# A change to a kernel

A Trainium2 kernel in raw Bass. Each change is traced through the code before it is run; then its result is given, and at the end why.

## The inputs

From the reference program:

~~~python
kernel_name = 'mk_macaron_d1_jaxref_r4_0ed17a'
~~~

The reference program's inputs, by name, type and shape:

~~~text
L0_attn_x: float32 [4, 1024, 512]
L0_attn_W_in: float32 [2048, 512]
L0_attn_conv_w: float32 [1024, 4]
L0_attn_conv_b: float32 [1024]
L0_attn_Wx: float32 [160, 1024]
L0_attn_dt_ln_w: float32 [128]
L0_attn_b_ln_w: float32 [16]
L0_attn_c_ln_w: float32 [16]
L0_attn_Wdt: float32 [1024, 128]
L0_attn_dt_bias: float32 [1024]
L0_attn_A: float32 [1024, 16]
L0_attn_D: float32 [1024]
L0_attn_Wout: float32 [512, 1024]
L0_ffn_gate_w: float32 [1408, 512]
L0_ffn_up_w: float32 [1408, 512]
L0_ffn_down_w: float32 [512, 1408]
L0_ffn_gate_s: float32 [1408]
L0_ffn_up_s: float32 [1408]
L0_ffn_down_s: float32 [512]
~~~

## The kernel

This version passes the check below. Parts that the changes do not touch are left out, as marked.

~~~python
from contextlib import ExitStack
import numpy as np
import concourse.bass as bass
from concourse import mybir
P = 128
TC = 512
NCH = 8
H = 512
NI = 8
N = 16
J = 11
# ... lines 12 to 17 stand in the diff
F32 = mybir.dt.float32
F32R = mybir.dt.float32r
ALU = mybir.AluOpType
ACT = mybir.ActivationFunctionType
# ... lines 22 to 36 stand in the diff
        self.n = 0
# ... lines 38 to 68 stand in the diff
            ins.then_inc(sem[0].handle, sem[1])
def macaron(nc, x_in, wp_in, wx_in, wdt_in, const_in, lnw_in, ident_in, out):
    ctx = ExitStack()
    with ctx:
        def sb(name, shape, dt=F32):
            return ctx.enter_context(nc.sbuf_tensor(name, shape, dt))
        def counter(name):
            return Counter(ctx.enter_context(nc.semaphore(name)))
        def dram(name, shape, dt=F32):
            return nc.dram_tensor(name, shape, dt).ap()
        wsp = dram("wsp", [NPIECE, P, 2, 512])
        xn_d = [dram(f"xn{s}_d", [NCH * TC, H]) for s in range(3)]
        x2_d = dram("x2_d", [NCH * TC, H])
# ... lines 82 to 87 stand in the diff
        y_d = dram("y_d", [NCH * TC, NI * P])
        wring = sb("wring", [P, SLOTS, 2, 512], F32R)
        wxs = sb("wxs", [P, 2, NI, R + 2 * N], F32R)
        wdts = sb("wdts", [P, 2, NI * P], F32R)
        xnb = sb("xnb", [P, 4, H])
        xT = sb("xT", [P, 2, 4, TC], F32R)
        act = sb("act", [P, 2, J, TC], F32R)
        th = sb("th", [P, 2, TC])
# ... lines 96 to 102 stand in the diff
        bn = sb("bn", [P, 4, 32])
        bT = sb("bT", [P, P])
        st = sb("st", [P, 4, 6])
        mv = sb("mv", [P, 4, 2])
        ve = sb("ve", [P, 4])
        rs = sb("rs", [P, 4])
        mhalf = sb("mhalf", [P, 12])
        hsave = sb("hsave", [P, NI, 4])
        cst = sb("cst", [P, NCONST])
# ... lines 112 to 120 stand in the diff
        cT = sb("cT", [P, 2, 4, N])
# ... lines 122 to 138 stand in the diff
        H_GS, H_US, H_DS, H_CW, H_CB = 0, 11, 22, 26, 58
        hc = lambda i: csh[:, i:i + 1]
# ... lines 141 to 190 stand in the diff
                ring_pos[0] += 1
                s = k % SLOTS
                ring_tok[k] = M.dma(l_w[s], wring[:, s, :, :].bitcast(F32), wsp[plan[k]], t_slot_free[s],
                                    piece_ready[plan[k]])
        def piece(n):
            k = ring_pos[1]
            assert plan[k] == n, (k, plan[k], n)
            while ring_pos[0] < min(k + SLOTS, len(plan)):
                if ring_pos[0] >= SLOTS and ring_pos[0] - SLOTS >= k:
                    break
                ring_load()
            ring_pos[1] += 1
            return k % SLOTS, ring_tok[k]
        def release(slot, tok):
            t_slot_free[slot] = tok
        bank_n = [0]
        bank_free = [(), ()]
        def bank():
            b = bank_n[0] % 2
# ... lines 210 to 216 stand in the diff
                for k in range(nk):
# ... lines 218 to 239 stand in the diff
            return free.get(name, ())
        def split(b_or_src, hi, lo, t_src, hi_eng="act", lo_eng="dve", waits=()):
            t_hi = M.op(hi_eng, lambda e: e.activation(hi, b_or_src, ACT.Copy), t_src, *waits)
            t_lo = M.op(lo_eng, lambda e: e.tensor_tensor(lo, b_or_src, hi, ALU.subtract), t_hi)
            return t_hi, t_lo
# ... lines 245 to 247 left out
        def make_xT(t_in):
            toks = []
            for k in range(4):
# ... lines 251 to 253 left out
                t_hi, t_lo = split(pm[b][:, :], xT[:, 0, k, :], xT[:, 1, k, :], t, waits=freed("xT"))
                bank_free[b] = (t_hi, t_lo)
                toks += [t_hi, t_lo]
            free["xnb"] = (t,)
            return tuple(toks[-2:])
# ... lines 259 to 275 stand in the diff
            t = M.dma(l_x, tb[:, 4:8, :], x_in[c * TC:(c + 1) * TC, :].rearrange("(t p) h -> p t h", p=P),
                      *freed("tb4"))
            for tt in range(4):
                t_mv = stats(tt, t)
            free["tb4"] = ()
            normalise(0, c, t_mv)
        def tail(nk, first_piece, scale, t_act, x_src, x_dst, s, c, last_out=False):
# ... lines 283 to 286 left out
            for ht in range(4):
# ... lines 288 to 290 left out
                for kk in kp:
                    slot, t_w = piece(n_piece)
                    n_piece += 1
                    for pw, px in PARTS:
                        for k in range(kk):
                            i += 1
                            f = lambda e, b=b, pw=pw, px=px, k=k, base=base, slot=slot, first=(i == 1), end=(i == done_mm): e.matmul(
                                pm[b][:, :], wring[:, slot, pw, k * P:(k + 1) * P], act[:, px, base + k, :],
# ... lines 299 to 309 stand in the diff
                    fn = lambda e, ht=ht, b=b: e.activation(tb[:, ht, :], pm[b][:, :], ACT.Copy, scale=scale)
                else:
                    fn = lambda e, ht=ht, b=b: e.activation(tb[:, ht, :], pm[b][:, :], ACT.Copy,
                                                            scale=hc(scale + ht))
# ... lines 314 to 316 left out
            for tt in range(4):
# ... lines 318 to 320 left out
                t_r = M.op("dve", lambda e, b=b, tt=tt: e.tensor_tensor(
# ... lines 322 to 334 left out
        def ffn(first, c):
            s_in, s_out = (0, 1) if first else (2, None)
            t_xT = make_xT(xn_tok.pop((s_in, c)))
            prefetch()
            for j in range(J):
                r = j % 2
                slot, t_w = piece(GU + 2 * j)
# ... lines 342 to 348 stand in the diff
                bank_free[b] = (t_a,)
                slot, t_w = piece(GU + 2 * j + 1)
                b, w = bank()
                t = gemm(b, slot, t_w, w, t_xT)
                t_h = M.op("dve", lambda e, b=b, r=r, j=j: e.scalar_tensor_tensor(
                    hd[:, r, :], aa[:, r, :], hc(H_US + j), pm[b][:, :], ALU.mult, ALU.mult),
# ... lines 355 to 361 stand in the diff
                tail(J, DN, H_DS, (t_hi, t_lo), x_in, x2_d, 1, c)
            else:
# ... lines 364 to 370 stand in the diff
        post_ready = {}
        def prep(c):
            even = c % 2 == 0
            t_xT = make_xT(xn_tok.pop((1, c)))
            prefetch()
            u_tok = []
            for i in range(NI):
                r = i % 2
                slot, t_w = piece(WIN + i)
# ... lines 380 to 419 stand in the diff
                    t_q = M.op("act", lambda e, b=b, tt=tt, a=a, lo=lo, hi_=hi_: e.activation(
                        tb[:, 4, P * a:P * a + hi_ - lo], pm[b][:, lo:hi_], ACT.Square,
                        accum_out=ssq[:, tt, a:a + 1]),
# ... lines 423 to 446 stand in the diff
            t_hi, t_lo = split(pm[b][:, :], act[:, 0, NI, :], act[:, 1, NI, :], t, waits=freed("act"))
            bank_free[b] = (t_hi, t_lo)
# ... lines 449 to 509 stand in the diff
            u_tok, g_tok = post_ready[c]
            y_tok = y_ready[c]
            for i in range(NI):
# ... lines 513 to 523 left out
                t_m = M.op("dve", lambda e, b=b, r=r, i=i, tmp=tmp: e.scalar_tensor_tensor(
                    tmp, th[:, r, :], col(C_D + i), pm[b][:, :], ALU.mult, ALU.add), t, t_u, *w0)
                bank_free[b] = (t_m,)
                free["th", r] = (t_m,)
# ... lines 528 to 534 stand in the diff
            tail(NI, WO, 0.5, (t_hi, t_lo), x2_d, x3_d, 2, c)
        y_ready = {}
        sfree = {}
# ... lines 538 to 646 stand in the diff
        steps = []
        for s in range(-1, NCH + 1):
            m = []
# ... lines 650 to 670 left out
        at = [0]
        want = [(dict(ffn1=0, prep=1, ffn2=2)[k], c) for k, c in order if k != "post"]
        def prefetch():
            at[0] += 1
            if at[0] < len(want) and want[at[0]] in ln_out:
                xn_tok[want[at[0]]] = load_xn(*want[at[0]], (ln_out[want[at[0]]],))
        def need_xn(key):
            if key not in xn_tok:
# ... lines 679 to 719 stand in the diff
    return np.asarray(w).reshape(rows, P, kk, P).transpose(0, 3, 2, 1).reshape(rows, P, kk * P)
def kernel(**inputs):
    import concourse.bacc as bacc
# ... lines 723 to 753 left out
~~~

## The check

Each version is built for the chip and then run in the instruction-level simulator with its race detector on. The run must end, and the outputs must be finite and agree with the reference within bounds. A version can fail by a data race, a semaphore race, a deadlock, NaN or inf, wrong values, a read of memory that it has not written, or a refusal by the build. The simulator fills memory that was never written with NaN and refuses most reads of bytes that still belong to an earlier tile. The race detector takes semaphore waits and drains, with what follows from them, as order. Queue order serves between TensorE's matmuls and transposes, except in the row-tile case below; on another engine it does not order a compute instruction's write after an earlier compute instruction's read, whatever the distance. It also counts as data races, when nothing orders them, two engines on one PSUM bank and 32-partition quadrant, reads included; two matmuls from different row tiles of one tiling mode into one bank and quadrant; and two Pool instructions in which different Q7 cores both read or both write the same 16 partitions, the cores being counted from each operand's start partition. A wait on an engine's compute instruction covers its earlier compute instructions. Most reads of SBUF or PSUM bytes last written under another tensor's name are refused, padding included.

## Change 1, to the kernel above

~~~diff
--- before.py
+++ after.py
@@ -12,6 +12,7 @@
 R = 128
 HALO = 3
 SLOTS = 4
+LO = "pool"
 GU, DN, WIN, WO = 0, 2 * J, 2 * J + 12, 2 * J + 28
 NPIECE = 2 * J + 12 + 16 + 8
 EPS = 1e-5
@@ -22,15 +23,6 @@
 C_GS, C_US, C_DS, C_CW, C_CB, C_DTB, C_D, C_A = 0, 11, 22, 26, 58, 66, 74, 82
 C_TLN = 210
 NCONST = 211
-class Queue:
-    def __init__(self):
-        self.items = []
-    def add(self, key, waits, fn, sem):
-        self.items.append((key, len(self.items), waits, fn, sem))
-    def flush(self, out):
-        self.items.sort(key=lambda x: (x[0], x[1]))
-        out.extend(self.items)
-        self.items = []
 class Counter:
     def __init__(self, handle):
         self.handle = handle
@@ -38,31 +30,104 @@
     def up(self, by):
         self.n += by
         return (self, self.n)
+def span(eng, n, block):
+    if eng == "pe":
+        return 0.107 if block else max(n, 64) / 2400.0
+    if eng == "act":
+        return 0.25 + n / 1200.0
+    if eng == "dve":
+        return 0.07 + n / 960.0
+    return 0.15 + n / 445.0
 class Thread:
-    def __init__(self, queues, counters):
-        self.q = queues
-        self.c = counters
-        self.now = 0.0
-    def op(self, eng, fn, *waits, key=None):
+    def __init__(self, rank, streams, counter, name, engines):
+        self.rank = rank
+        self.streams = streams
+        self.c = {e: counter(f"{name}_{e}") for e in engines}
+    def put(self, eng, key, waits, fn, sem, time, table=None):
+        waits = [w for w in waits if w is not None]
+        self.streams.setdefault((eng, key), (self.rank, []))[1].append((waits, fn, sem, time, table))
+    def op(self, eng, fn, *waits, n=TC, table=None):
         done = self.c[eng].up(1)
-        self.q[eng].add(self.now if key is None else key, waits, fn, (self.c[eng], 1))
+        self.put(eng, id(self), waits, fn, (self.c[eng], 1), span(eng, n, False), table)
         return done
-    def quiet(self, eng, fn, *waits, key=None):
-        self.q[eng].add(self.now if key is None else key, waits, fn, None)
-    def dma(self, counter, out, in_, *waits, key=None):
+    def matmul(self, fn, *waits, n=TC, block=False, last=False):
+        done = self.c["pe"].up(1) if last else None
+        self.put("pe", id(self), waits, fn, (self.c["pe"], 1) if last else None, span("pe", n, block))
+        return done
+    def dma(self, counter, out, in_, *waits):
         done = counter.up(16)
-        self.q["sp"].add(self.now if key is None else key, waits,
-                         lambda e: e.dma_start(out, in_), (counter, 16))
+        size = 4
+        for d in out.shape:
+            size *= d
+        self.put("sp", id(counter), waits, lambda e: e.dma_start(out, in_), (counter, 16), size / 270e3)
         return done
-def play(eng, items):
-    passed = {}
-    for _, _, waits, fn, sem in items:
-        for w in waits:
-            if w is None:
-                continue
-            counter, value = w
-            if passed.get(id(counter), 0) < value:
-                passed[id(counter)] = value
+def merge(streams, start):
+    reach = {}
+    order = {}
+    clock = {}
+    table = [None]
+    dma = [0.0]
+    heads = {k: 0 for k in streams}
+    by_engine = {}
+    for (eng, key), (rank, items) in streams.items():
+        by_engine.setdefault(eng, []).append((rank, (eng, key)))
+    for v in by_engine.values():
+        v.sort(key=lambda x: x[0])
+    left = sum(len(items) for _, items in streams.values())
+    while left:
+        best = None
+        for eng, those in by_engine.items():
+            free = clock.get(eng, 0.0)
+            for rank, k in those:
+                items = streams[k][1]
+                h = heads[k]
+                if h == len(items):
+                    continue
+                waits, _, _, _, tab = items[h]
+                at = free
+                for c, v in waits:
+                    if v <= start.get(c, 0):
+                        continue
+                    r = reach.get((c, v))
+                    if r is None:
+                        break
+                    at = max(at, r)
+                else:
+                    cost = at
+                    if eng == "act" and tab and table[0] and tab != table[0]:
+                        cost += 2.5
+                    cost += 0.01 * rank
+                    if best is None or cost < best[0]:
+                        best = (cost, at, eng, k)
+        assert best is not None, "the streams wait for each other"
+        _, at, eng, k = best
+        waits, fn, sem, time, tab = streams[k][1][heads[k]]
+        heads[k] += 1
+        left -= 1
+        order.setdefault(eng, []).append((waits, fn, sem))
+        if eng == "sp":
+            clock[eng] = at + 0.06
+            dma[0] = max(dma[0], at) + time
+            end = max(dma[0], at) + 2.0
+        else:
+            if eng == "act" and tab:
+                if table[0] and tab != table[0]:
+                    at += 1.3
+                table[0] = tab
+            end = at + time
+            clock[eng] = end
+            end += 0.1
+        if sem is not None:
+            c, by = sem
+            c_now = reach.get((c, "now"), start.get(c, 0)) + by
+            reach[c, "now"] = c_now
+            reach[c, c_now] = max(end, reach.get((c, c_now - by), 0.0))
+    return order, max(clock.values())
+def play(eng, items, passed):
+    for waits, fn, sem in items:
+        for counter, value in waits:
+            if passed.get(counter, 0) < value:
+                passed[counter] = value
                 eng.wait_ge(counter.handle, value)
         ins = fn(eng)
         if sem is not None:
@@ -82,6 +147,7 @@
         x3_d = dram("x3_d", [NCH * TC, H])
         u_d = dram("u_d", [NCH, NI, P, TC])
         sg_d = dram("sg_d", [NCH, NI, P, TC])
+        xd_d = dram("xd_d", [NCH, NI, P, TC])
         dl_d = dram("dl_d", [NCH, NI, P, TC])
         du_d = dram("du_d", [NCH, NI, P, TC])
         b_d = dram("b_d", [NCH, N, TC])
@@ -96,7 +162,7 @@
         aa = sb("aa", [P, 2, TC])
         hd = sb("hd", [P, 2, TC])
         tb = sb("tb", [P, 8, TC])
-        hb = sb("hb", [P, 2, TC + 4])
+        hb = sb("hb", [P, TC + 4])
         ssb = sb("ssb", [P, 4, R + 2 * N])
         ssq = sb("ssq", [P, 4, 3])
         rr = sb("rr", [P, 4, 3])
@@ -112,9 +178,10 @@
         csh = sb("csh", [P, 11 + 11 + 4 + 40])
         lnw = sb("lnw", [P, 2 * N])
         ident = sb("ident", [P, P])
+        sp3 = sb("sp3", [P, 3, TC])
         dls = sb("dls", [P, 4, TC])
         dus = sb("dus", [P, 4, TC])
-        bring = sb("bring", [P, 3, TC])
+        bring = sb("bring", [P, 2, TC])
         sbuf = sb("sbuf", [P, 3, 4, TC])
         acc = sb("acc", [P, 2, 4, 512])
         carry = sb("carry", [P, N, NI])
@@ -122,17 +189,22 @@
         pm = [ctx.enter_context(nc.psum_tensor(f"pm{i}", [P, 512], F32)) for i in range(2)]
         pa = [ctx.enter_context(nc.psum_tensor(f"pa{i}", [P, 512], F32)) for i in range(2)]
         pt = [ctx.enter_context(nc.psum_tensor(f"pt{i}", [P, 512], F32)) for i in range(4)]
-        q = {e: Queue() for e in ("sp", "act", "dve", "pool", "pe")}
-        done = {e: [] for e in q}
-        M = Thread(q, {e: counter("m_" + e) for e in q})
-        S = Thread(q, {e: counter("s_" + e) for e in q})
+        streams = {}
+        ENG = ("act", "dve", "pool", "pe")
+        Z = Thread(5, streams, counter, "z", ENG)
+        M = Thread(1, streams, counter, "m", ENG)
+        L = Thread(0, streams, counter, "l", ENG)
+        D = Thread(2, streams, counter, "d", ENG)
+        S = Thread(4, streams, counter, "s", ENG)
+        T = Thread(3, streams, counter, "t", ENG)
         def ld(name, n=1):
             return [counter(f"{name}{i}") for i in range(n)]
         l_const, l_w, l_wst = ld("l_const"), ld("l_w", SLOTS), ld("l_wst", 4)
         l_xn, l_x, st_x, st_xn = ld("l_xn")[0], ld("l_x")[0], ld("st_x")[0], ld("st_xn")[0]
-        st_u, st_g, st_dl, l_u = ld("st_u", 2), ld("st_g", 2), ld("st_dl", 2), ld("l_u", 2)
+        st_u, st_g, st_dl, l_u = ld("st_u", 2), ld("st_g", 2), ld("st_dl")[0], ld("l_u", 2)
         st_b, l_y, l_g = ld("st_b")[0], ld("l_y", 2), ld("l_g", 2)
-        l_dl, l_du, l_b, st_y = ld("l_dl", 4), ld("l_du", 4), ld("l_b", 3), ld("st_y", 2)
+        l_dl, l_du, l_b, st_y = ld("l_dl", 4), ld("l_du", 4), ld("l_b", 2), ld("st_y", 2)
+        st_xd, l_xd, l_ud, st_du = ld("st_xd", 2), ld("l_xd")[0], ld("l_ud")[0], ld("st_du")[0]
         stores = []
         def col(i, n=1):
             return cst[:, i:i + n]
@@ -141,50 +213,46 @@
         c0 = l_const[0]
         for dst, src in ((cst[:, :], const_in), (ident[:, :], ident_in),
                          (lnw[:, :], lnw_in.broadcast_to([P, 2 * N]))):
-            t_const = M.dma(c0, dst, src)
-        t_half = M.op("pool", lambda e: e.memset(mhalf[:, :], -0.5))
-        t_bn0 = M.op("pool", lambda e: e.memset(bn[:, :, :], 0.0))
-        t_h1 = M.op("dve", lambda e: e.tensor_scalar(csh[:, 0:11], col(C_GS, 11), 0.5, None, ALU.mult), t_const)
-        M.op("dve", lambda e: e.tensor_tensor(csh[:, 11:22], csh[:, 0:11], col(C_US, 11), ALU.mult), t_h1)
-        t_csh = M.op("dve", lambda e: e.tensor_scalar(csh[:, 22:66], col(C_DS, 44), 0.5, None, ALU.mult))
-        stage_w = tb[:, :, :].rearrange("p a b -> p (a b)")
-        t_wx = M.dma(ld("l_wx")[0], stage_w[:, 0:NI * 160], wx_in)
-        t_wd = M.dma(ld("l_wd")[0], stage_w[:, 2048:3072], wdt_in)
-        t_wd2 = M.op("dve", lambda e: e.tensor_scalar(stage_w[:, 2048:3072], stage_w[:, 2048:3072],
+            t_const = Z.dma(c0, dst, src)
+        t_half = Z.op("pool", lambda e: e.memset(mhalf[:, :], -0.5))
+        t_bn0 = Z.op("pool", lambda e: e.memset(bn[:, :, :], 0.0))
+        t_h1 = Z.op("dve", lambda e: e.tensor_scalar(csh[:, 0:11], col(C_GS, 11), 0.5, None, ALU.mult), t_const)
+        Z.op("dve", lambda e: e.tensor_tensor(csh[:, 11:22], csh[:, 0:11], col(C_US, 11), ALU.mult), t_h1)
+        t_csh = Z.op("dve", lambda e: e.tensor_scalar(csh[:, 22:66], col(C_DS, 44), 0.5, None, ALU.mult))
+        stage_w = acc[:, :, :, :].rearrange("p a b n -> p (a b n)")
+        t_wx = Z.dma(ld("l_wx")[0], stage_w[:, 0:NI * 160], wx_in)
+        t_wd = Z.dma(ld("l_wd")[0], stage_w[:, 2048:3072], wdt_in)
+        t_wd2 = Z.op("dve", lambda e: e.tensor_scalar(stage_w[:, 2048:3072], stage_w[:, 2048:3072],
                                                       col(C_TLN), None, ALU.mult), t_wd)
         wxv = wxs[:, :, :, :].rearrange("p a k n -> p a (k n)")
-        t_a = M.op("act", lambda e: e.activation(wxv[:, 0, :], stage_w[:, 0:NI * 160], ACT.Copy), t_wx)
-        t_b = M.op("act", lambda e: e.activation(wdts[:, 0, :], stage_w[:, 2048:3072], ACT.Copy), t_wd2)
-        M.op("dve", lambda e: e.tensor_tensor(wxv[:, 1, :], stage_w[:, 0:NI * 160], wxv[:, 0, :],
+        t_a = Z.op("act", lambda e: e.activation(wxv[:, 0, :], stage_w[:, 0:NI * 160], ACT.Copy), t_wx)
+        t_b = Z.op("act", lambda e: e.activation(wdts[:, 0, :], stage_w[:, 2048:3072], ACT.Copy), t_wd2)
+        t_wxsplit = Z.op("dve", lambda e: e.tensor_tensor(wxv[:, 1, :], stage_w[:, 0:NI * 160], wxv[:, 0, :],
                                               ALU.subtract), t_a)
-        t_wsplit = M.op("dve", lambda e: e.tensor_tensor(wdts[:, 1, :], stage_w[:, 2048:3072],
+        t_wsplit = Z.op("dve", lambda e: e.tensor_tensor(wdts[:, 1, :], stage_w[:, 2048:3072],
                                                          wdts[:, 0, :], ALU.subtract), t_b)
-        raw = [sbuf[:, 0, r, :] for r in range(4)]
-        t_raw_free, t_slot_free, piece_ready = [None] * 4, [None] * SLOTS, {}
-        l_raw = ld("l_raw", 4)
-        st_p = ld("st_p", SLOTS)
-        split_done = [None] * NPIECE
+        raw_free, part_free, piece_ready, raw_tok = [None] * 4, [None] * 4, {}, {}
+        l_raw, st_p = ld("l_raw", 4), ld("st_p", 4)
+        parts = sbuf[:, 1:3, :, :].rearrange("p a (b c) n -> p (a b) c n", c=2)
+        def load_raw(n):
+            raw_tok[n] = Z.dma(l_raw[n % 4], sbuf[:, 0, n % 4, :], wp_in[n], raw_free[n % 4])
+        for n in range(3):
+            load_raw(n)
         for n in range(NPIECE):
-            r, s = n % 4, n % SLOTS
-            def load(n=n, r=r):
-                return M.dma(l_raw[r], raw[r], wp_in[n], t_raw_free[r])
-            if n < 3:
-                split_done[n] = load()
+            r = n % 4
             if n + 3 < NPIECE:
-                r3 = (n + 3) % 4
-                split_done[n + 3] = M.dma(l_raw[r3], raw[r3], wp_in[n + 3], t_raw_free[r3])
-            t_ld = split_done[n]
-            t_hi = M.op("act", lambda e, r=r, s=s: e.activation(wring[:, s, 0, :], raw[r], ACT.Copy),
-                        t_ld, t_slot_free[s])
-            t_lo = M.op("dve", lambda e, r=r, s=s: e.tensor_tensor(
-                wring[:, s, 1, :], raw[r], wring[:, s, 0, :], ALU.subtract), t_hi)
-            t_raw_free[r] = t_lo
-            t_slot_free[s] = M.dma(st_p[s], wsp[n], wring[:, s, :, :].bitcast(F32), t_lo)
-            piece_ready[n] = t_slot_free[s]
-        t_setup_tail = list(t_raw_free)
+                load_raw(n + 3)
+            t_hi = Z.op("act", lambda e, r=r: e.activation(parts[:, r, 0, :].bitcast(F32R), sbuf[:, 0, r, :], ACT.Copy),
+                        raw_tok[n], part_free[r])
+            t_lo = Z.op("dve", lambda e, r=r: e.tensor_tensor(
+                parts[:, r, 1, :].bitcast(F32R), sbuf[:, 0, r, :], parts[:, r, 0, :].bitcast(F32R),
+                ALU.subtract), t_hi)
+            raw_free[r] = t_lo
+            part_free[r] = piece_ready[n] = Z.dma(st_p[r], wsp[n], parts[:, r, :, :], t_lo)
         plan = []
         ring_pos = [0, 0]
         ring_tok = {}
+        t_slot_free = [None] * SLOTS
         def ring_load():
             k = ring_pos[0]
             if k < len(plan):
@@ -210,7 +278,7 @@
             bank_n[0] += 1
             return b, bank_free[b]
         PARTS = ((0, 0), (0, 1), (1, 0))
-        def mm(b, lhs, rhs, nk, n, waits, last):
+        def mm(b, lhs, rhs, nk, n, waits):
             total = 3 * nk
             i = 0
             for pw, px in PARTS:
@@ -218,22 +286,14 @@
                     i += 1
                     f = lambda e, pw=pw, px=px, k=k, first=(i == 1), end=(i == total): e.matmul(
                         pm[b][:, 0:n], lhs(pw, k), rhs(px, k), start=first, stop=end)
-                    if i == total:
-                        t = M.op("pe", f)
-                    else:
-                        M.quiet("pe", f, *(waits if i == 1 else ()))
-                    M.now += n / 2400.0
+                    t = M.matmul(f, *(waits if i == 1 else ()), n=n, last=(i == total))
             return t
         def turn(b, blocks, waits):
             for i, (dst, src) in enumerate(blocks):
                 f = lambda e, dst=dst, src=src: e.matmul(dst, src, ident[:, :], is_transpose=True,
                                                          start=True, stop=True)
                 w = (t_const,) + tuple(waits) if i == 0 else ()
-                if i == len(blocks) - 1:
-                    t = M.op("pe", f, *w)
-                else:
-                    M.quiet("pe", f, *w)
-                M.now += 0.107
+                t = M.matmul(f, *w, block=True, last=(i == len(blocks) - 1))
             return t
         free = {}
         def freed(name):
@@ -259,17 +319,17 @@
         ln_out = {}
         x_ready = {}
         def stats(tt, t_x):
-            t = M.op("dve", lambda e: e.bn_stats(st[:, tt, :], tb[:, 4 + tt, :]), t_x)
-            return M.op("dve", lambda e: e.bn_aggr(mv[:, tt, :], st[:, tt, :]), t)
+            t = L.op("dve", lambda e: e.bn_stats(st[:, tt, :], tb[:, 4 + tt, :]), t_x)
+            return L.op("dve", lambda e: e.bn_aggr(mv[:, tt, :], st[:, tt, :]), t, n=16)
         def normalise(s, c, t_mv):
-            t = M.op("dve", lambda e: e.tensor_scalar(ve[:, :], mv[:, :, 1], EPS, None, ALU.add), t_mv)
-            t = M.op("pool", lambda e: e.tensor_tensor(rs[:, :], ve[:, :], mhalf[:, 0:4], ALU.pow), t, t_half)
+            t = L.op("dve", lambda e: e.tensor_scalar(ve[:, :], mv[:, :, 1], EPS, None, ALU.add), t_mv, n=16)
+            t = L.op("pool", lambda e: e.tensor_tensor(rs[:, :], ve[:, :], mhalf[:, 0:4], ALU.pow), t, t_half, n=200)
             for tt in range(4):
-                t_xn = M.op("dve", lambda e, tt=tt: e.tensor_scalar(
+                t_xn = L.op("dve", lambda e, tt=tt: e.tensor_scalar(
                     tb[:, tt, :], tb[:, 4 + tt, :], mv[:, tt, 0:1], rs[:, tt:tt + 1],
-                    ALU.subtract, ALU.mult), t, *freed("tb0"))
+                    ALU.subtract, ALU.mult), t, *freed("tb0"), n=TC // 2)
             dst = xn_d[s][c * TC:(c + 1) * TC, :].rearrange("(t p) h -> p t h", p=P)
-            ln_out[s, c] = M.dma(st_xn, dst, tb[:, 0:4, :], t_xn)
+            ln_out[s, c] = L.dma(st_xn, dst, tb[:, 0:4, :], t_xn)
             free["tb0"] = (ln_out[s, c],)
             free["tb4"] = free.get("tb4", ()) + (t_xn,)
         def pre_norm(c):
@@ -299,11 +359,7 @@
                                 start=first, stop=end)
                             ws = ((t_w,) if (pw, px, k) == (0, 0, 0) else ()) + (
                                 (*w, *t_act) if i == 1 else ())
-                            if (pw, px) == (1, 0) and k == kk - 1:
-                                t = M.op("pe", f, *ws)
-                            else:
-                                M.quiet("pe", f, *ws)
-                            M.now += 0.213
+                            t = M.matmul(f, *ws, last=((pw, px) == (1, 0) and k == kk - 1))
                     release(slot, t)
                     base += kk
                 if isinstance(scale, float):
@@ -342,7 +398,7 @@
                 b, w = bank()
                 t = gemm(b, slot, t_w, w, t_xT)
                 t_th = M.op("act", lambda e, b=b, r=r, j=j: e.activation(
-                    th[:, r, :], pm[b][:, :], ACT.Tanh, scale=hc(H_GS + j)), t, t_csh, *freed(("th", r)))
+                    th[:, r, :], pm[b][:, :], ACT.Tanh, scale=hc(H_GS + j)), t, t_csh, *freed(("th", r)), table="tanh")
                 t_a = M.op("dve", lambda e, b=b, r=r: e.scalar_tensor_tensor(
                     aa[:, r, :], th[:, r, :], 1.0, pm[b][:, :], ALU.add, ALU.mult), t_th, *freed(("aa", r)))
                 free["th", r] = (t_a,)
@@ -355,7 +411,7 @@
                     t, t_a, *freed(("hd", r)))
                 free["aa", r] = (t_h,)
                 bank_free[b] = (t_h,)
-                t_hi, t_lo = split(hd[:, r, :], act[:, 0, j, :], act[:, 1, j, :], t_h, waits=freed("act"))
+                t_hi, t_lo = split(hd[:, r, :], act[:, 0, j, :], act[:, 1, j, :], t_h, lo_eng=LO, waits=freed("act"))
                 free["hd", r] = (t_hi, t_lo)
             free["xT"] = (t,)
             if first:
@@ -364,7 +420,7 @@
                 tail(J, DN, H_DS, (t_hi, t_lo), x3_d, out, None, c, last_out=True)
         def gemm(b, slot, t_w, w, t_xT):
             t = mm(b, lambda p, k: wring[:, slot, p, k * P:(k + 1) * P], lambda p, k: xT[:, p, k, :],
-                   4, TC, (t_w, *w, *t_xT), None)
+                   4, TC, (t_w, *w, *t_xT))
             release(slot, t)
             return t
         scan_ready = {}
@@ -380,40 +436,40 @@
                 b, w = bank()
                 t = gemm(b, slot, t_w, w, t_xT)
                 t_h = M.op("act", lambda e, b=b, r=r: e.activation(
-                    hb[:, r, HALO:HALO + TC], pm[b][:, :], ACT.Copy), t, *freed(("hb", r)))
+                    hb[:, HALO:HALO + TC], pm[b][:, :], ACT.Copy), t, *freed("hb"))
                 bank_free[b] = (t_h,)
                 if even:
-                    t_halo = M.op("dve", lambda e, r=r: e.memset(hb[:, r, 0:HALO], 0.0), *freed(("hb", r)))
+                    t_halo = M.op("dve", lambda e, r=r: e.memset(hb[:, 0:HALO], 0.0), *freed("hb"), n=1)
                     t_sv = M.op("dve", lambda e, r=r, i=i: e.tensor_copy(
-                        hsave[:, i, 0:HALO], hb[:, r, TC:TC + HALO]), t_h)
+                        hsave[:, i, 0:HALO], hb[:, TC:TC + HALO]), t_h, n=1)
                 else:
                     t_halo = M.op("dve", lambda e, r=r, i=i: e.tensor_copy(
-                        hb[:, r, 0:HALO], hsave[:, i, 0:HALO]), t_h, hs_tok[i])
+                        hb[:, 0:HALO], hsave[:, i, 0:HALO]), t_h, hs_tok[i], n=1)
                     t_sv = t_halo
                 hs_tok[i] = t_sv
                 cw = lambda k, i=i: hc(H_CW + 4 * i + k)
                 t_c = M.op("dve", lambda e, r=r, i=i, cw=cw: e.tensor_scalar(
-                    aa[:, r, :], hb[:, r, 0:TC], cw(0), hc(H_CB + i), ALU.mult, ALU.add),
+                    aa[:, r, :], hb[:, 0:TC], cw(0), hc(H_CB + i), ALU.mult, ALU.add),
                     t_h, t_halo, t_csh, *freed(("aa", r)))
                 for k in range(1, 4):
                     t_c = M.op("dve", lambda e, r=r, k=k, cw=cw: e.scalar_tensor_tensor(
-                        aa[:, r, :], hb[:, r, k:k + TC], cw(k), aa[:, r, :], ALU.mult, ALU.add), t_c)
-                free["hb", r] = (t_c,)
+                        aa[:, r, :], hb[:, k:k + TC], cw(k), aa[:, r, :], ALU.mult, ALU.add), t_c)
+                free["hb"] = (t_c,)
                 t_th = M.op("act", lambda e, r=r: e.activation(th[:, r, :], aa[:, r, :], ACT.Tanh),
-                            t_c, *freed(("th", r)))
+                            t_c, *freed(("th", r)), table="tanh")
                 t_u = M.op("dve", lambda e, r=r: e.scalar_tensor_tensor(
                     hd[:, r, :], th[:, r, :], 1.0, aa[:, r, :], ALU.add, ALU.mult), t_th, *freed(("hd", r)))
                 free["th", r] = (t_u,)
                 free["aa", r] = (t_u,)
-                t_hi, t_lo = split(hd[:, r, :], act[:, 0, i, :], act[:, 1, i, :], t_u, waits=freed("act"))
+                t_hi, t_lo = split(hd[:, r, :], act[:, 0, i, :], act[:, 1, i, :], t_u, lo_eng=LO, waits=freed("act"))
                 t_st = M.dma(st_u[r], u_d[c, i], hd[:, r, :], t_u)
                 u_tok.append(t_st)
                 free["hd", r] = (t_hi, t_lo, t_st)
-            sq_junk = tb[:, 4, 0:R]
+            w_tb4 = freed("tb4")
             for tt in range(4):
                 b, w = bank()
                 t = mm(b, lambda p, k, tt=tt: act[:, p, k, tt * P:(tt + 1) * P],
-                       lambda p, k: wxs[:, p, k, :], NI, R + 2 * N, (*w, t_hi, t_lo, t_wsplit), None)
+                       lambda p, k: wxs[:, p, k, :], NI, R + 2 * N, (*w, t_hi, t_lo, t_wsplit))
                 t_s = M.op("act", lambda e, b=b, tt=tt: e.activation(
                     ssb[:, tt, :], pm[b][:, 0:R + 2 * N], ACT.Copy), t, *freed("ssb"))
                 for a, (lo, hi_) in enumerate(((0, R), (R, R + N), (R + N, R + 2 * N))):
@@ -423,24 +479,42 @@
                         t_s, *(freed("tb4") if tt == 0 else (t_q,)))
                 bank_free[b] = (t_q,)
             free["act"] = (t,)
-            t1 = M.op("dve", lambda e: e.tensor_scalar(rr[:, :, 0:1], ssq[:, :, 0:1], 1.0 / R, EPS,
-                                                       ALU.mult, ALU.add), t_q)
-            t2 = M.op("dve", lambda e: e.tensor_scalar(rr[:, :, 1:3], ssq[:, :, 1:3], 1.0 / N, EPS,
-                                                       ALU.mult, ALU.add))
-            t_rr = M.op("pool", lambda e: e.tensor_tensor(
+            t1 = L.op("dve", lambda e: e.tensor_scalar(rr[:, :, 0:1], ssq[:, :, 0:1], 1.0 / R, EPS,
+                                                       ALU.mult, ALU.add), t_q, *freed("rr"), n=4)
+            t2 = L.op("dve", lambda e: e.tensor_scalar(rr[:, :, 1:3], ssq[:, :, 1:3], 1.0 / N, EPS,
+                                                       ALU.mult, ALU.add), t_q, n=8)
+            t_rr = L.op("pool", lambda e: e.tensor_tensor(
                 rr[:, :, :].rearrange("p a b -> p (a b)"), rr[:, :, :].rearrange("p a b -> p (a b)"),
-                mhalf[:, :], ALU.pow), t1, t2)
+                mhalf[:, :], ALU.pow), t1, t2, t_half, n=300)
             tsn = tb[:, 5, :]
             for tt in range(4):
-                t_ts = M.op("dve", lambda e, tt=tt: e.tensor_scalar(
-                    tsn[:, tt * P:(tt + 1) * P], ssb[:, tt, 0:R], rr[:, tt, 0:1], None, ALU.mult), t_rr, *freed("tb4"))
-                M.op("dve", lambda e, tt=tt: e.scalar_tensor_tensor(
+                L.op("dve", lambda e, tt=tt: e.tensor_scalar(
+                    tsn[:, tt * P:(tt + 1) * P], ssb[:, tt, 0:R], rr[:, tt, 0:1], None, ALU.mult),
+                    t_rr, *w_tb4, n=R)
+                L.op("dve", lambda e, tt=tt: e.scalar_tensor_tensor(
                     bn[:, tt, 0:N], ssb[:, tt, R:R + N], rr[:, tt, 1:2], lnw[:, 0:N], ALU.mult, ALU.mult),
-                    t_bn0, *freed("bn"))
-                t_ct = M.op("dve", lambda e, tt=tt: e.scalar_tensor_tensor(
+                    t_bn0, t_const, *freed("bn"), n=N)
+                t_ct = L.op("dve", lambda e, tt=tt: e.scalar_tensor_tensor(
                     cT[:, c % 2, tt, :], ssb[:, tt, R + N:R + 2 * N], rr[:, tt, 2:3], lnw[:, N:2 * N],
-                    ALU.mult, ALU.mult))
+                    ALU.mult, ALU.mult), *cT_free.get(c % 2, ()), n=N)
+            free["rr"] = (t_ct,)
             free["ssb"] = (t_ct,)
+            g_tok = []
+            for i in range(NI):
+                r = i % 2
+                slot, t_w = piece(WIN + NI + i)
+                b, w = bank()
+                t = gemm(b, slot, t_w, w, t_xT)
+                t_th = M.op("act", lambda e, b=b, r=r: e.activation(th[:, r, :], pm[b][:, :], ACT.Tanh, scale=0.5),
+                            t, *freed(("th", r)), table="tanh")
+                t_g = M.op("dve", lambda e, b=b, r=r: e.scalar_tensor_tensor(
+                    hd[:, r, :], th[:, r, :], 1.0, pm[b][:, :], ALU.add, ALU.mult), t_th, *freed(("hd", r)))
+                free["th", r] = (t_g,)
+                bank_free[b] = (t_g,)
+                t_st = M.dma(st_g[r], sg_d[c, i], hd[:, r, :], t_g)
+                g_tok.append(t_st)
+                free["hd", r] = (t_st,)
+            free["xT"] = (t,)
             b, w = bank()
             t = turn(b, [(pm[b][:, tt * P:(tt + 1) * P], tsn[:, tt * P:(tt + 1) * P]) for tt in range(4)],
                      (t_ct, *w))
@@ -449,61 +523,48 @@
             b, w = bank()
             t = turn(b, [(pm[b][:, 0:P], bn[:, :, :].rearrange("p a b -> p (a b)"))], w)
             free["bn"] = (t,)
+            t_turn = t
             t_bt = M.op("act", lambda e, b=b: e.activation(bT[:, :], pm[b][:, 0:P], ACT.Copy),
                         t, *freed("bT"))
             bank_free[b] = (t_bt,)
             for tt in range(4):
                 t_bs = M.dma(st_b, b_d[c, :, tt * P:(tt + 1) * P], bT[32 * tt:32 * tt + N, :], t_bt)
             free["bT"] = (t_bs,)
-            g_tok = []
+            x_tok = []
             for i in range(NI):
                 r = i % 2
-                slot, t_w = piece(WIN + NI + i)
-                b, w = bank()
-                t = gemm(b, slot, t_w, w, t_xT)
-                t_th = M.op("act", lambda e, b=b, r=r: e.activation(th[:, r, :], pm[b][:, :], ACT.Tanh, scale=0.5),
-                            t, *freed(("th", r)))
-                t_g = M.op("dve", lambda e, b=b, r=r: e.scalar_tensor_tensor(
-                    hd[:, r, :], th[:, r, :], 1.0, pm[b][:, :], ALU.add, ALU.mult), t_th, *freed(("hd", r)))
-                free["th", r] = (t_g,)
-                bank_free[b] = (t_g,)
-                t_st = M.dma(st_g[r], sg_d[c, i], hd[:, r, :], t_g)
-                g_tok.append(t_st)
+                b, w = bank()
+                t = mm(b, lambda p, k, i=i: wdts[:, p, i * P:(i + 1) * P], lambda p, k: act[:, p, NI, :],
+                       1, TC, (*w, t_hi, t_lo, t_wsplit))
+                t_x = M.op("act", lambda e, b=b, r=r, i=i: e.activation(
+                    hd[:, r, :], pm[b][:, :], ACT.Identity, bias=col(C_DTB + i)), t, *freed(("hd", r)))
+                bank_free[b] = (t_x,)
+                t_st = M.dma(st_xd[r], xd_d[c, i], hd[:, r, :], t_x)
+                x_tok.append(t_st)
                 free["hd", r] = (t_st,)
-            free["xT"] = (t,)
+            free["act"] = free["act"] + (t,)
+            free["tb4"] = (t_turn,)
+            X_, E_, W_ = (sp3[:, a, :] for a in range(3))
             d_tok = []
-            first = freed("tb0") + freed("tb4")
             for i in range(NI):
-                r = i % 2
-                t_ul = M.dma(l_u[r], th[:, r, :], u_d[c, i], u_tok[i], *freed(("th", r)))
-                b, w = bank()
-                t = mm(b, lambda p, k, i=i: wdts[:, p, i * P:(i + 1) * P], lambda p, k: act[:, p, NI, :],
-                       1, TC, (*w, t_hi, t_lo), None)
-                E_, L_, W_, M_ = (tb[:, 4 * r + a, :] for a in range(4))
-                bias = col(C_DTB + i)
-                t_e = M.op("act", lambda e, b=b, E_=E_, bias=bias: e.activation(E_, pm[b][:, :], ACT.Abs, bias=bias),
-                           t, *freed(("tb", r)), *(first if i < 2 else ()), t_ct)
-                t_m = M.op("act", lambda e, b=b, M_=M_, bias=bias: e.activation(M_, pm[b][:, :], ACT.Relu, bias=bias), t)
-                bank_free[b] = (t_m,)
-                t_e = M.op("act", lambda e, E_=E_: e.activation(E_, E_, ACT.Exp, scale=-1.0), t_e)
-                t_w1 = M.op("act", lambda e, E_=E_, W_=W_: e.activation(W_, E_, ACT.Identity, bias=1.0), t_e)
-                t_l = M.op("act", lambda e, E_=E_, L_=L_: e.activation(L_, E_, ACT.Ln, bias=1.0), t_e)
-                t_q = M.op("dve", lambda e, E_=E_, W_=W_: e.scalar_tensor_tensor(
-                    W_, W_, 1.0, E_, ALU.subtract, ALU.subtract), t_w1)
-                t_q = M.op("dve", lambda e, L_=L_, W_=W_: e.tensor_tensor(L_, L_, W_, ALU.subtract), t_q, t_l)
-                t_d = M.op("dve", lambda e, L_=L_, M_=M_, r=r: e.tensor_tensor(
-                    aa[:, r, :], M_, L_, ALU.add), t_q, *freed(("aa", r)))
-                free["tb", r] = (t_d,)
-                t_du = M.op("pool", lambda e, r=r: e.tensor_tensor(
-                    hd[:, r, :], aa[:, r, :], th[:, r, :], ALU.mult), t_d, t_ul, *freed(("hd", r)))
-                free["th", r] = (t_du,)
-                t_s1 = M.dma(st_dl[r], dl_d[c, i], aa[:, r, :], t_d)
-                t_s2 = M.dma(st_u[r], du_d[c, i], hd[:, r, :], t_du)
-                free["aa", r] = (t_s1, t_du)
-                free["hd", r] = (t_s2,)
+                t_x = D.dma(l_xd, X_, xd_d[c, i], x_tok[i], *freed("spX"))
+                t_e = D.op("act", lambda e: e.activation(E_, X_, ACT.Abs), t_x, *freed("spE"))
+                t_e = D.op("act", lambda e: e.activation(E_, E_, ACT.Exp, scale=-1.0), t_e)
+                t_w = D.op("act", lambda e: e.activation(W_, E_, ACT.Identity, bias=1.0), t_e, *freed("spW"))
+                t_q = D.op("dve", lambda e: e.scalar_tensor_tensor(
+                    W_, W_, 1.0, E_, ALU.subtract, ALU.subtract), t_w)
+                t_l = D.op("act", lambda e: e.activation(E_, E_, ACT.Ln, bias=1.0), t_q, table="ln")
+                t_l = D.op("dve", lambda e: e.tensor_tensor(E_, E_, W_, ALU.subtract), t_l)
+                t_u = D.dma(l_ud, W_, u_d[c, i], u_tok[i], t_l)
+                t_d = D.op("dve", lambda e: e.scalar_tensor_tensor(
+                    X_, X_, 0.0, E_, ALU.max, ALU.add), t_l)
+                free["spE"] = (t_d,)
+                t_du = D.op("pool", lambda e: e.tensor_tensor(W_, X_, W_, ALU.mult), t_d, t_u)
+                t_s1 = D.dma(st_dl, dl_d[c, i], X_, t_d)
+                t_s2 = D.dma(st_du, du_d[c, i], W_, t_du)
+                free["spX"] = (t_s1, t_du)
+                free["spW"] = (t_s2,)
                 d_tok.append((t_s1, t_s2))
-            free["act"] = free["act"] + (t,)
-            free["tb0"] = free["tb4"] = freed(("tb", 0)) + freed(("tb", 1)) + (t_q,)
             scan_ready[c] = (d_tok, t_bs, t_ct)
             post_ready[c] = (u_tok, g_tok)
         def post(c):
@@ -528,7 +589,7 @@
                 t_h = M.op("dve", lambda e, r=r, tmp=tmp: e.tensor_tensor(
                     hd[:, r, :], tmp, aa[:, r, :], ALU.mult), t_m, t_g, *freed(("hd", r)))
                 free["aa", r] = (t_h,)
-                t_hi, t_lo = split(hd[:, r, :], act[:, 0, i, :], act[:, 1, i, :], t_h, waits=freed("act"))
+                t_hi, t_lo = split(hd[:, r, :], act[:, 0, i, :], act[:, 1, i, :], t_h, lo_eng=LO, waits=freed("act"))
                 free["hd", r] = (t_hi, t_lo)
             free["tb0"] = freed("tb0") + (t, t_h)
             free["yb", 0] = free["yb", 1] = ()
@@ -538,109 +599,92 @@
         bload = {}
         def sf(name):
             return sfree.get(name, ())
-        hist = {"g": 0}
-        PEND = []
-        def scan(c, period):
+        cT_free = {}
+        turn_no = [0]
+        def scan(c):
             d_tok, t_b, t_ct = scan_ready[c]
             second = c % 2 == 1
-            G0 = 0.0
-            dl_tok, du_tok = {}, {}
-            def load_d(ig, k, key):
-                i = 4 * ig + k
-                dl_tok[ig, k] = S.dma(l_dl[k], dls[:, k, :], dl_d[c, i], d_tok[i][0], *sf(("dl", k)), key=key)
-            def load_u(ig, k, key):
-                i = 4 * ig + k
-                du_tok[ig, k] = S.dma(l_du[k], dus[:, k, :], du_d[c, i], d_tok[i][1], *sf("du"), key=key)
-            def load_b(g, key):
-                n = g % N
-                s = (hist["g"] + g) % 3
-                bload[g] = S.dma(l_b[s], bring[:, s, :], b_d[c, n:n + 1, :].broadcast_to([P, TC]),
-                                 t_b, *sf(("b", s)), key=key)
+            g0 = turn_no[0]
+            dl_tok, du_tok, b_tok = {}, {}, {}
+            def load_d(ig, k):
+                dl_tok[ig, k] = S.dma(l_dl[k], dls[:, k, :], dl_d[c, 4 * ig + k], d_tok[4 * ig + k][0],
+                                      *sf(("dl", k)))
+            def load_u(ig, k):
+                du_tok[ig, k] = S.dma(l_du[k], dus[:, k, :], du_d[c, 4 * ig + k], d_tok[4 * ig + k][1],
+                                      *sf("du"))
+            def load_b(g):
+                s2 = (g0 + g) % 2
+                b_tok[g] = S.dma(l_b[s2], bring[:, s2, :], b_d[c, g % N:g % N + 1, :].broadcast_to([P, TC]),
+                                 t_b, *sf(("b", s2)))
             for k in range(4):
-                load_d(0, k, 0.0)
-                load_u(0, k, 0.0)
-            load_b(0, 0.0)
-            load_b(1, 0.0)
-            def weigh(ig, n, g, toks, key):
-                for tt in range(4):
-                    kk = key + 0.11 * tt * period
-                    a = acc[:, ig, tt, :]
-                    if n == 0:
-                        f = lambda e, tt=tt, a=a: e.tensor_scalar(a, pt[tt][:, :], cT[:, c % 2, tt, 0:1],
-                                                                  None, ALU.mult)
-                        w = sf(("acc", ig))
-                    else:
-                        f = lambda e, tt=tt, a=a: e.scalar_tensor_tensor(
-                            a, pt[tt][:, :], cT[:, c % 2, tt, n:n + 1], a, ALU.mult, ALU.add)
-                        w = sf(("accw", ig, tt))
-                    t = S.op("dve", f, toks[tt], t_ct, *w, key=kk)
-                    sfree["accw", ig, tt] = (t,)
-                    sfree["pt", tt] = (t,)
-                if n == N - 1:
-                    t_s = S.dma(st_y[ig], y_d[c * TC:(c + 1) * TC, ig * 512:(ig + 1) * 512].rearrange(
-                        "(t p) n -> p t n", p=P), acc[:, ig, :, :], t, key=key + 0.45 * period)
-                    sfree["acc", ig] = (t_s,)
-                    y_ready.setdefault(c, []).append(t_s)
-            pending = None
+                load_d(0, k)
+                load_u(0, k)
+            load_b(0)
             for g in range(2 * N):
                 ig, n = g // N, g % N
-                base = (g + G0) * period
-                s3 = (hist["g"] + g) % 3
-                if g + 2 < 2 * N:
-                    load_b(g + 2, base)
-                t_p = S.op("pool", lambda e, s3=s3: e.tensor_tensor(
-                    sbuf[:, s3, :, :], dus[:, :, :], bring[:, s3:s3 + 1, :].broadcast_to([P, 4, TC]), ALU.mult),
-                    bload[g], *[du_tok[ig, k] for k in range(4)], *sf(("sb", s3)), key=base)
-                sfree["b", s3] = (t_p,)
+                s2, s3 = (g0 + g) % 2, (g0 + g) % 3
+                if g + 1 < 2 * N:
+                    load_b(g + 1)
+                t_p = S.op("pool", lambda e, s2=s2, s3=s3: e.tensor_tensor(
+                    sbuf[:, s3, :, :], dus[:, :, :], bring[:, s2:s2 + 1, :].broadcast_to([P, 4, TC]), ALU.mult),
+                    b_tok[g], *[du_tok[ig, k] for k in range(4)], *sf(("sb", s3)), n=4 * TC)
+                sfree["b", s2] = (t_p,)
                 if n == N - 1:
                     sfree["du"] = (t_p,)
                     if ig == 0:
                         for k in range(4):
-                            load_u(1, k, base + 0.1 * period)
+                            load_u(1, k)
                 for k in range(4):
                     i = 4 * ig + k
-                    kb = base + 0.11 * k * period
                     pb = k % 2
                     t_e = S.op("act", lambda e, k=k, i=i, pb=pb, n=n: e.activation(
                         pa[pb][:, :], dls[:, k, :], ACT.Exp, scale=col(C_A + i * N + n)),
-                        dl_tok[ig, k], *sf(("pa", pb)), key=kb)
+                        dl_tok[ig, k], t_const, *sf(("pa", pb)))
                     if n == N - 1:
                         sfree["dl", k] = (t_e,)
                         if ig == 0:
-                            load_d(1, k, kb)
+                            load_d(1, k)
                     init = carry[:, n, i:i + 1] if second else 0.0
                     d = sbuf[:, s3, k, :]
                     t_sc = S.op("dve", lambda e, d=d, pb=pb, init=init: e.tensor_tensor_scan(
                         d, pa[pb][:, :], d, init, ALU.mult, ALU.add), t_e, t_p,
-                        *(sf("carry") if second else ()), key=kb)
+                        *(sf("carry") if second else ()))
                     sfree["pa", pb] = (t_sc,)
-                frees = ()
-                if not second:
+                t_c = None
+                if second:
+                    sfree["carry_rd"] = (t_sc,)
+                else:
                     t_c = S.op("act", lambda e, s3=s3, ig=ig, n=n: e.activation(
                         carry[:, n, 4 * ig:4 * ig + 4], sbuf[:, s3, :, TC - 1], ACT.Copy),
-                        t_sc, *sf("carry_rd"), key=base + 0.5 * period)
+                        t_sc, *sf("carry_rd"), n=4)
                     sfree["carry"] = (t_c,)
-                    frees = (t_c,)
-                else:
-                    sfree["carry_rd"] = (t_sc,)
-                if pending is not None:
-                    weigh(*pending, key=base + 0.5 * period)
-                toks = []
                 for tt in range(4):
-                    kt = base + (0.5 + 0.11 * (tt + 1)) * period
                     for k in range(4):
                         f = lambda e, tt=tt, k=k, s3=s3: e.matmul(
                             pt[tt][:, k * P:(k + 1) * P], sbuf[:, s3, k, tt * P:(tt + 1) * P], ident[:, :],
                             is_transpose=True, start=True, stop=True)
-                        w = (t_sc, *sf(("pt", tt))) if k == 0 else ()
-                        if k == 3:
-                            toks.append(S.op("pe", f, *w, key=kt))
-                        else:
-                            S.quiet("pe", f, *w, key=kt)
-                sfree["sb", s3] = (toks[-1], *frees)
-                pending = (ig, n, g, toks)
-            weigh(*pending, key=(2 * N + G0) * period)
-            hist["g"] += 2 * N
+                        w = (t_sc, t_const, *sf(("pt", tt))) if k == 0 else ()
+                        t_t = T.matmul(f, *w, block=True, last=(k == 3))
+                    a = acc[:, ig, tt, :]
+                    if n == 0:
+                        f = lambda e, tt=tt, a=a, c=c: e.tensor_scalar(a, pt[tt][:, :], cT[:, c % 2, tt, 0:1],
+                                                                       None, ALU.mult)
+                        w = sf(("acc", ig))
+                    else:
+                        f = lambda e, tt=tt, a=a, c=c, n=n: e.scalar_tensor_tensor(
+                            a, pt[tt][:, :], cT[:, c % 2, tt, n:n + 1], a, ALU.mult, ALU.add)
+                        w = sf(("accw", ig, tt))
+                    t_a = T.op("dve", f, t_t, t_ct, *w)
+                    sfree["accw", ig, tt] = (t_a,)
+                    sfree["pt", tt] = (t_a,)
+                sfree["sb", s3] = (t_t, t_c)
+                if n == N - 1:
+                    t_s = T.dma(st_y[ig], y_d[c * TC:(c + 1) * TC, ig * 512:(ig + 1) * 512].rearrange(
+                        "(t p) n -> p t n", p=P), acc[:, ig, :, :], t_a)
+                    sfree["acc", ig] = (t_s,)
+                    y_ready.setdefault(c, []).append(t_s)
+            cT_free[c % 2] = (t_a,)
+            turn_no[0] += 2 * N
         hs_tok = [None] * NI
         xn_tok = {}
         order = []
@@ -679,41 +723,36 @@
                 xn_tok[key] = load_xn(*key, (ln_out[key],))
         for c in range(NCH):
             pre_norm(c)
-        free["raw"] = tuple(t_setup_tail)
-        for sname in range(3):
-            sfree["sb", sname] = tuple(t_setup_tail)
-        def flush():
-            for e in q:
-                q[e].flush(done[e])
-        flush()
+        for i in range(3):
+            sfree["sb", i] = tuple(part_free)
+        sfree["acc", 0] = sfree["acc", 1] = (t_wsplit, t_wxsplit)
         stage = dict(ffn1=lambda c: ffn(True, c), ffn2=lambda c: ffn(False, c), prep=prep, post=post)
         for s, m in steps:
-            M.now = 0.0
             for kind, c in m:
                 if kind != "post":
                     need_xn((dict(ffn1=0, prep=1, ffn2=2)[kind], c))
                 stage[kind](c)
             if 0 <= s < NCH:
-                scan(s, max(M.now, 170.0) / (2 * N + 1.5))
-            flush()
+                scan(s)
+        done, about = merge(streams, {})
         block = ctx.enter_context(nc.Block())
         @block.sync
         def _(e):
-            play(e, done["sp"])
+            play(e, done["sp"], {})
             for cn, v in stores:
                 e.wait_ge(cn.handle, v)
         @block.scalar
         def _(e):
-            play(e, done["act"])
+            play(e, done["act"], {})
         @block.vector
         def _(e):
-            play(e, done["dve"])
+            play(e, done["dve"], {})
         @block.gpsimd
         def _(e):
-            play(e, done["pool"])
+            play(e, done["pool"], {})
         @block.tensor
         def _(e):
-            play(e, done["pe"])
+            play(e, done["pe"], {})
 def _cols(v, n):
     return np.ascontiguousarray(np.asarray(v).reshape(n, P).T)
 def _pieces(w, rows, kk):
~~~

### Trace

1. Hunks in order.
 - `LO = "pool"` is added. `Queue` goes. `Thread` now keeps one stream per engine and thread, and one SP stream per DMA counter. `merge` interleaves the streams and `play` emits them.
 - DRAM `xd_d` is added. `hb` shrinks to one buffer, `sp3` is added, `bring` goes from 3 slots to 2.
 - Threads Z, M, L, D, S, T each get four engine semaphores. `st_dl` becomes single, and `st_xd`, `l_xd`, `l_ud`, `st_du` are new.
 - Setup stages weights in `acc`, and pieces in `sbuf` slots 1 and 2.
 - `mm`, `turn` and `tail` use `M.matmul`. Statistics move to L.
 - FFN, prep and post put the low half on Pool.
 - Prep moves the gate GEMMs earlier, stores pre-activations to `xd_d`, and D computes softplus in `sp3`.
 - Scan splits into S and T. `cT_free` is added.

2. Streams and deadlock. Could `merge` produce an order that waits on itself? Every token comes from an operation emitted earlier in Python, and each stream keeps emission order, so the globally first unissued operation always has its predecessors issued. `merge` emits only heads whose waits appear in `reach`, so the emitted order is feasible. `None` tokens are filtered in `put`. Each engine counter is raised by one engine's one stream, so waiting for value v covers all earlier operations of that thread there. Closed.

3. Lambdas run after all tracing. Scan's functions bind `s2`, `s3`, `k`, `i`, `pb`, `n`, `tt`, `a`, `c`. D's lambdas use only `X_, E_, W_`, constant per call. `mm` binds `pw`, `px`, `k` and its own parameters. Closed.

4. Space, in bytes per partition.
 - wring 16384, wxs 10240, wdts 8192, xnb 8192, xT 16384, act 45056: 104448.
 - th, aa, hd 12288, tb 16384, hb 2064, ssb 2560, ssq and rr 96: 137840.
 - bn, bT 1024, small statistics 208, hsave 128, cst 844, csh 264, lnw 128, ident 512: 140948.
 - sp3 6144, dls and dus 16384, bring 4096, sbuf 24576, acc 16384, carry 512, cT 512: 209556.
 
 The Trainium skill (SBUF) gives about 208 KiB usable. That leaves about 3,300 bytes, more than 32-byte rounding of about 35 tensors could take. PSUM is 2+2+4 = 8 banks.

5. Setup staging. `stage_w` has 4096 columns and uses 0..1279 and 2048..3071. The first scan write to `acc` at n = 0 waits for `(t_wsplit, t_wxsplit)`, which follow `t_a` and `t_b`. Good. Pieces: for n = 0, raw slot 3 is loaded free. For n = 1, piece 4 goes to slot 0 with `raw_free[0]` = `t_lo` of piece 0. `parts[:, r]` is rewritten at n = 4 after `part_free[0]`, so `st_p[0]` has one DMA in flight. Scan's first Pool write in each `sbuf` slot waits for all four `part_free` tokens, and these follow the raw reads. `piece_ready` guards ring loads.

6. Constants, since M no longer carries the setup in its queue. `turn` waits for `t_const`; FFN's tanh and prep's convolution wait for `t_csh`, which follows `t_const` on Z's DVE stream. S and T wait for `t_const`. L waits for `t_half`, `t_bn0` and `t_const`. The `wxs` matmuls wait for `t_wsplit`, which covers `t_wxsplit`. Does the ACT read `bias=col(C_DTB + i)` lack a wait? M's earlier tanh on ACT waited for `t_csh`. Closed.

7. One `hb`. Tile i = 1 writes `hb[:, 3:515]` after `t_c` of i = 0, the last convolution on DVE; that covers `t_sv`, the earlier read. The even memset waits for the same token; the odd halo copy waits for `t_h`. `hsave` is rewritten in the next even chunk only after `t_h`, which waited for the odd chunk's last `t_c`. Reads end at column 514 of 516.

8. Pool low half. It reads `hd` and `act` and writes `act`, all in SBUF, so the no-PSUM rule holds. `t_lo` waits for `t_hi`, which waited for `freed("act")`. Consumers take the last `t_hi, t_lo`; the Pool counter covers earlier tiles. Splits from `pm` keep the DVE default. All Pool operands start at partition 0, so cores keep their partitions.

9. Prep's shared buffers. `tsn` is written after `t_rr`, which follows `t_q`, and after `w_tb4`. `free["tb4"] = (t_turn,)`: `t_turn` follows the first turn, which waited for `t_ct`, hence `t_q` and the junk writes too. `ssq` is rewritten after `t_s`, which waited for the old `t_ct`, after `t1` and `t2`. `cT` parity waits for `cT_free`, T's last multiply. `xT` is released by the last gate GEMM; piece order stays WIN+0..15. `hd` passes u, g, x uses, each after the previous store. Does dropping prep's release of `tb0` expose post? Post releases only `tb0` and `yb`; its loads are left out, and nothing printed shows it touching slots 4 to 7 under that token.

10. D, i = 0 then 1. X is loaded after `x_tok`; E = |X| then exp; W = E+1; DVE forms (W-1)-E; Ln overwrites E only after `t_q`. E -= W precedes the `u_d` load into W. `t_d` overwrites X with max(X,0)+E; Pool forms X*W. At i = 1, X waits for `t_s1` and `t_du`, E for `t_d`, W for `t_s2`. Each of `l_xd`, `l_ud`, `st_dl`, `st_du` has one DMA in flight, so no wait is met early. The arithmetic matches the old relu plus corrected log.

11. Scan. Slot g%2: `load_b(1)` is free; `load_b(2)` waits for `t_p(0)`; the next chunk starts in slot 0 after `t_p(30)`. `sbuf` slot g%3: g = 3 waits for T's last transpose of g = 0 and the carry copy. `g0` = 32 continues the turn, slot 2 following slot 1. `dus` reloads after `t_p` at n = 15, `dls` after `t_e`. Carry writes in chunk 2 wait for `carry_rd`, chunk 1's last scan. `pa` banks alternate between ACT and DVE under tokens; `pt[tt]` is rewritten after its multiply. At n = 0 `acc` waits for its store, later n for `accw`.

12. PE interleaving of M and T uses separate banks (`pm`, `pt`), so T's start flags cannot clear M's accumulation bits; the Trainium skill (PSUM) limits clearing to the written bank.

13. No printed line gives a fault. The riskiest new access is D's in-place reuse of W for the `u_d` load, closed by `t_u = D.dma(l_ud, W_, u_d[c, i], u_tok[i], t_l)`. What remains uncertain is post's omitted waits on `tb`. The forecast is a pass.

Verdict before the run: it passes the check (chance of passing: 77 in 100).

### Result

The version passed the check.

## Why change 1 passed

A near version failed with a data race:

~~~text
RaceCondition: Single-core race (core 0)
WRITE(tb) without proper synchronization with prior op WRITE(tb) that updates l_x0 to 16, but this WRITE only waited on l_x0 >= 0. Both are SDMA packets (numbered per (queue, engine) ring, over the whole run, in the order their producers registered them): prior is packets on HWDGE queue of SP (qSPDynamicHW) engines 0,1,2,3,4,5,6,7,8,9,10,11,12,13,14,15 (#0 on engine 0); current is packets on HWDGE queue of SP (qSPDynamicHW) engines 0,1,2,3,4,5,6,7,8,9,10,11,12,13,14,15 (#5 on engine 0): same ring (engine 0), but no packet from #0 up to (not including) #5 carries DMB or WB, and a bit on the lat [cut]
[cut]
~~~

From that version to this one:

~~~diff
--- before.py
+++ after.py
@@ -220,5 +220,5 @@
         Z.op("dve", lambda e: e.tensor_tensor(csh[:, 11:22], csh[:, 0:11], col(C_US, 11), ALU.mult), t_h1)
         t_csh = Z.op("dve", lambda e: e.tensor_scalar(csh[:, 22:66], col(C_DS, 44), 0.5, None, ALU.mult))
-        stage_w = tb[:, :, :].rearrange("p a b -> p (a b)")
+        stage_w = acc[:, :, :, :].rearrange("p a b n -> p (a b n)")
         t_wx = Z.dma(ld("l_wx")[0], stage_w[:, 0:NI * 160], wx_in)
         t_wd = Z.dma(ld("l_wd")[0], stage_w[:, 2048:3072], wdt_in)
@@ -228,5 +228,5 @@
         t_a = Z.op("act", lambda e: e.activation(wxv[:, 0, :], stage_w[:, 0:NI * 160], ACT.Copy), t_wx)
         t_b = Z.op("act", lambda e: e.activation(wdts[:, 0, :], stage_w[:, 2048:3072], ACT.Copy), t_wd2)
-        Z.op("dve", lambda e: e.tensor_tensor(wxv[:, 1, :], stage_w[:, 0:NI * 160], wxv[:, 0, :],
+        t_wxsplit = Z.op("dve", lambda e: e.tensor_tensor(wxv[:, 1, :], stage_w[:, 0:NI * 160], wxv[:, 0, :],
                                               ALU.subtract), t_a)
         t_wsplit = Z.op("dve", lambda e: e.tensor_tensor(wdts[:, 1, :], stage_w[:, 2048:3072],
@@ -726,4 +726,5 @@
         for i in range(3):
             sfree["sb", i] = tuple(part_free)
+        sfree["acc", 0] = sfree["acc", 1] = (t_wsplit, t_wxsplit)
         stage = dict(ffn1=lambda c: ffn(True, c), ffn2=lambda c: ffn(False, c), prep=prep, post=post)
         for s, m in steps:
~~~

The easiest break is the setup scratch. `pre_norm` fills `tb[:, 4:8, :]` on `l_x`, waiting only for `*freed("tb4")`, which is empty for the first chunk. In the earlier passing kernel, setup and `pre_norm` shared thread M's SP queue, whose piece DMAs waited for later DVE tokens that covered the staging reads. Here the `l_x` load is still M's (`t = M.dma(l_x, ...)`) and has a separate SP stream from Z's staging loads, and `merge` favours M's rank 1 over Z's rank 5, so M's load can be issued first.

In the near version `stage_w` lay in `tb`. `wdt_in` went to columns 2048 to 3071, slots 4 and 5. The message has a write of `tb` following the `l_x0` load with a wait of only 0. It does not name the second DMA. Likely it is the `wdt_in` load: after `l_x` at #0, the three `c0` loads and `l_wx` precede it, which makes it #5.

The passing version stages in `acc`. No DMA loads into that buffer later, and its first scan write waits through `sfree["acc", 0] = sfree["acc", 1] = (t_wsplit, t_wxsplit)`, which follows both loads and all staging reads. The rule is the message's: the same ring does not order two DMA writes. The DMA skill page agrees, naming the completion semaphore as the order.

On a chip. No chip run of this version is shown, and a pass in the simulator leaves that open.

The trace in hindsight. The forecast was right. Step 5 decided it: it closes the reuse of `acc` through `(t_wsplit, t_wxsplit)`. It does not ask why `tb` was unsafe under separate streams, and step 13 ranks D's reload of W as riskiest instead. Step 9 is false in "Post releases only `tb0` and `yb`": the printed lines of post also set `free["th", r]`, `free["aa", r]` and `free["hd", r]`, though none of these is a slot of `tb`. The byte total of 209556 recounts correctly. Step 9 rested on left-out lines of post; the result settles that doubt for the checker.

To carry over. When one program-ordered DMA queue is split into streams that a scheduler may reorder, check each setup scratch buffer against its first later user for an explicit wait, since order lent by the old queue's waits is gone.
